# Graph attention layer followed by a two-layer hypergraph convolution, per graph

A Trainium2 kernel in Tile, and a series of changes to it. Each change is traced through the code, then its result is given.

Each graph passes through an 8-head attention layer and a hypergraph convolution, with F = 512, DH = 1024, KF = 4 and KH = 8. `Order` collects step functions with a place, sorts them by place and issues them; under `tc.manual_schedule()` every engine's queue and the sync DMA queue keep that order, and graph n starts at place n * `STEP`. The framework derives all semaphores from tile accesses, and a tile whose tag has no free slot waits until an earlier tile's last access. PSUM holds four one-bank `ps` slots and one four-bank `pa` slot. For the first `DIRECT` graphs `turn` transposes on TensorE through `ps`; later graphs go through DRAM (`send`, `fetch`) and 32x32 vector transposes.

## The inputs

The reference program's inputs, by name, type and shape:

~~~text
x: float32 [128, 128, 512]
adj: float32 [128, 128, 128]
L0_gnn_W: float32 [8, 512, 64]
L0_gnn_b: float32 [8, 64]
L0_gnn_a_self: float32 [8, 64]
L0_gnn_a_neigh: float32 [8, 64]
L1_gnn_W1: float32 [1024, 512]
L1_gnn_b1: float32 [1024]
L1_gnn_gamma: float32 [1024]
L1_gnn_beta: float32 [1024]
L1_gnn_W2: float32 [512, 1024]
L1_gnn_b2: float32 [512]
~~~

## The kernel

This version passes the check below.

~~~python
from contextlib import ExitStack
import concourse.bass as bass
import concourse.tile as tile
from concourse import mybir
from concourse.masks import make_identity
from concourse._compat import with_exitstack
F32 = mybir.dt.float32
AF = mybir.ActivationFunctionType
ALU = mybir.AluOpType
AX = mybir.AxisListType
P = 128
B = 32
NB = P // B
EPS = 1e-5
NEG_BIG = 1e10
SLOPE = 0.2
TINY = 1e-37
G = 2
STEP = 22.4
DIRECT = 4
class Order:
    def __init__(self):
        self.todo = []
    def at(self, place, fn, *args):
        self.todo.append((place, len(self.todo), fn, args))
    def issue(self):
        for _, _, fn, args in sorted(self.todo, key=lambda t: t[:2]):
            fn(*args)
@with_exitstack
def gat_then_hypergraph_kernel(
    ctx: ExitStack,
    tc: tile.TileContext,
    x: bass.AP,
    adj: bass.AP,
    w0: bass.AP,
    b0: bass.AP,
    a_self: bass.AP,
    a_neigh: bass.AP,
    w1t: bass.AP,
    b1: bass.AP,
    gamma: bass.AP,
    beta: bass.AP,
    w2t: bass.AP,
    b2: bass.AP,
    out: bass.AP,
):
    nc = tc.nc
    N, C, F = x.shape
    H, _, U = w0.shape
    DH = w1t.shape[1]
    KF = F // P
    KH = DH // P
    HB = H // 2
    FB = HB * U
    QH = H // 4
    E = 2 * HB
    U1 = U + 1
    const = ctx.enter_context(tc.tile_pool(name="const", bufs=1))
    io = ctx.enter_context(tc.tile_pool(name="io", bufs=8))
    wk = ctx.enter_context(tc.tile_pool(name="wk", bufs=2))
    dr = ctx.enter_context(tc.tile_pool(name="dr", bufs=2, space=bass.MemoryType.DRAM))
    gp = ctx.enter_context(tc.tile_pool(name="gp", bufs=2))
    sm = ctx.enter_context(tc.tile_pool(name="sm", bufs=4))
    ps = ctx.enter_context(tc.tile_pool(name="ps", bufs=4, space=bass.MemoryType.PSUM))
    pa = ctx.enter_context(tc.tile_pool(name="pa", bufs=1, space=bass.MemoryType.PSUM))
    ctx.enter_context(tc.manual_schedule())
    def psum(name):
        return ps.tile([P, 512], F32, tag="ps", name=name)
    def psum4(name):
        return pa.tile([P, 4, 512], F32, tag="pa", name=name)
    ident = const.tile([P, P], F32, name="ident")
    make_identity(nc, ident)
    neghalf = const.tile([P, 1], F32, name="neghalf")
    nc.gpsimd.memset(neghalf, -0.5)
    S = [dict() for _ in range(N)]
    SP = [dict() for _ in range(N // G)]
    def load_x(n):
        S[n]["xt"] = io.tile([P, F], F32, tag="xt", name=f"xt_{n}")
        nc.sync.dma_start(S[n]["xt"], x[n])
    def load_adj(g):
        s = SP[g]
        s["at"] = gp.tile([P, G, P], F32, tag="at", name=f"at_{g}")
        nc.sync.dma_start(s["at"], adj[g * G : (g + 1) * G].rearrange("n c e -> c n e"))
        s["w"] = gp.tile([P, G, P], F32, tag="w", name=f"w_{g}")
        nc.sync.dma_start(s["w"], adj[g * G : (g + 1) * G, 0, :].partition_broadcast(P))
    load_x(0)
    ROWS = (a_self, a_neigh, b0, b1, b2)
    rows = const.tile([1, 4 * F + DH], F32, name="rows")
    gb = const.tile([2 * KH, P], F32, name="gb")
    at_row = 0
    row_of = []
    for v in ROWS:
        flat = v.rearrange("h u -> (h u)") if len(v.shape) == 2 else v
        width = flat.shape[0]
        nc.scalar.dma_start(rows[:, at_row : at_row + width], flat.unsqueeze(0))
        row_of.append(at_row)
        at_row += width
    load_adj(0)
    w0_sb = const.tile([P, KF, 2, FB + E], F32, name="w0_sb")
    w1_sb = const.tile([P, KF, DH], F32, name="w1_sb")
    w2_sb = const.tile([P, KH, F], F32, name="w2_sb")
    def load_w0(k):
        for b in range(2):
            nc.sync.dma_start(
                w0_sb[:, k, b, 0:FB].rearrange("p (h u) -> p h u", h=HB),
                w0[b * HB : (b + 1) * HB, k * P : (k + 1) * P, :].rearrange(
                    "h p u -> p h u"
                ),
            )
    def load_w1():
        nc.sync.dma_start(w1_sb, w1t.rearrange("(k p) h -> p k h", p=P))
    def load_w2():
        nc.sync.dma_start(gb[0:KH], gamma.rearrange("(k p) -> k p", p=P))
        nc.sync.dma_start(gb[KH : 2 * KH], beta.rearrange("(k p) -> k p", p=P))
        nc.sync.dma_start(w2_sb, w2t.rearrange("(k p) o -> p k o", p=P))
    ones = const.tile([1, P], F32, name="ones")
    nc.vector.memset(ones, 1.0)
    b0_bc = const.tile([P, F], F32, name="b0_bc")
    b1_bc = const.tile([P, DH], F32, name="b1_bc")
    b2_bc = const.tile([P, F], F32, name="b2_bc")
    bw_bc = const.tile([P, F], F32, name="bw_bc")
    gbT = const.tile([P, 2 * KH], F32, name="gbT")
    gmean = const.tile([P, KH], F32, name="gmean")
    a_bc = [psum(f"a_bc_{t}") for t in range(2)]
    an_bc = wk.tile([P, F], F32, tag="h1", name="an_bc")
    def spread(out, at):
        nc.tensor.matmul(out, ones, rows[:, at : at + F], start=True, stop=True)
    def score_rows():
        for t in range(2):
            spread(a_bc[t], row_of[t])
        nc.scalar.copy(an_bc, a_bc[1])
    def score_weights(k):
        for t in range(2):
            prod = wk.tile([P, 2, FB], F32, tag=("v", "zT")[t], name=f"prod_{t}_{k}")
            (nc.vector, nc.gpsimd)[t].tensor_tensor(
                prod,
                w0_sb[:, k, :, 0:FB],
                (a_bc[0], an_bc)[t].rearrange("p (b c) -> p b c", b=2),
                ALU.mult,
            )
            nc.vector.tensor_reduce(
                w0_sb[:, k, :, FB + t * HB : FB + (t + 1) * HB],
                prod.rearrange("p b (h u) -> p b h u", u=U),
                AX.X,
                ALU.add,
            )
    def bias_rows(i, out):
        for q in range(out.shape[1] // F):
            t = psum(f"bias_{i}_{q}")
            spread(t, row_of[i] + q * F)
            nc.scalar.copy(out[:, q * F : (q + 1) * F], t)
    def turn_gb():
        t = psum("gb_ps")
        nc.tensor.transpose(t[:, 0 : 2 * KH], gb, ident[0 : 2 * KH, 0 : 2 * KH])
        nc.vector.tensor_copy(gbT, t[:, 0 : 2 * KH])
        nc.vector.tensor_scalar(gmean, gbT[:, 0:KH], 1.0 / DH, None, ALU.mult)
    EW = P + QH
    pads = []
    for i in range(2):
        pad = const.tile([P, 2 * EW], F32, name=f"pad_{i}")
        nc.vector.memset(pad, 0.0)
        nc.vector.memset(
            pad[:, 0:P].rearrange("p (q y) -> p q y", y=32)[:, :, QH : 2 * QH], 1.0
        )
        nc.vector.memset(
            pad[:, P : 2 * P].rearrange("p (q y) -> p q y", y=32)[:, :, 0:QH], 1.0
        )
        pads.append(pad)
    dh = const.tile([P, QH], F32, name="dh")
    iq = ident.rearrange("p (q y) -> p q y", y=32)
    for j in range(QH):
        nc.vector.tensor_reduce(
            dh[:, j : j + 1], iq[:, :, j : 2 * QH : QH], AX.XY, ALU.add
        )
    diag = const.tile([P, QH, P], F32, name="diag")
    nc.vector.tensor_copy(diag, dh.unsqueeze(2).to_broadcast([P, QH, P]))
    NF = 3
    feats = []
    for i in range(NF):
        t = const.tile([P, H, U1], F32, name=f"feats_{i}")
        nc.gpsimd.memset(t[:, :, U : U + 1], 1.0)
        feats.append(t)
    sw = {}
    def second_rows(key):
        sw[key] = psum(f"{key}_ps")
        col = gbT[:, KH : 2 * KH] if key == "bw" else gmean
        for k in range(KH):
            nc.tensor.matmul(
                sw[key],
                col[:, k : k + 1].to_broadcast([P, P]),
                w2_sb[:, k],
                start=(k == 0),
                stop=(k == KH - 1),
            )
        if key == "bw":
            nc.scalar.copy(bw_bc, sw["bw"])
    def second_weights():
        for k in range(KH):
            nc.vector.scalar_tensor_tensor(
                w2_sb[:, k], w2_sb[:, k], gbT[:, k : k + 1], sw["cm"], ALU.mult, ALU.subtract
            )
    def norm_stats(n, key, pieces):
        st = sm.tile([P, len(pieces), 6], F32, tag="st", name=f"st_{key}{n}")
        for j, piece in enumerate(pieces):
            nc.vector.bn_stats(st[:, j, :], piece)
        S[n]["st" + key] = st
    def norm_rstd(n, key):
        mv = sm.tile([P, 2], F32, tag="mv", name=f"mv_{key}{n}")
        nc.vector.bn_aggr(mv, S[n].pop("st" + key))
        ve = sm.tile([P, 1], F32, tag="ve", name=f"ve_{key}{n}")
        nc.gpsimd.tensor_scalar(ve, mv[:, 1:2], EPS, None, ALU.add)
        rstd = sm.tile([P, 1], F32, tag="rstd" + key, name=f"rstd_{key}{n}")
        nc.gpsimd.tensor_tensor(rstd, ve, neghalf, ALU.pow)
        S[n]["mv" + key], S[n]["rstd" + key] = mv, rstd
    def norm_relu(n, key, out, xt):
        mv, rstd = S[n].pop("mv" + key), S[n].pop("rstd" + key)
        nmr = sm.tile([P, 1], F32, tag="nmr" + key, name=f"nmr_{key}{n}")
        nc.gpsimd.tensor_scalar(nmr, mv[:, 0:1], -1.0, rstd, ALU.mult, ALU.mult)
        nc.scalar.activation(out, xt, AF.Relu, bias=nmr, scale=rstd)
    def blocks(n, rows):
        if n < DIRECT:
            return rows.rearrange("p (k b y) -> p k b y", b=NB, y=B)
        return rows.rearrange("p (b k y) -> p k b y", b=NB, y=B)
    def send(n, key, rows, k):
        S[n][key + "r"] = rows
        if n < DIRECT:
            return
        d = dr.tile([P, NB, k * B], F32, tag=key + "d", name=f"{key}d_{n}")
        S[n][key + "d"] = d
        nc.sync.dma_start(d, rows.rearrange("p (b c) -> p b c", b=NB))
    def fetch(n, key, k):
        if n < DIRECT:
            return
        d = S[n].pop(key + "d")
        m = wk.tile(
            [P, NB, k * B], F32, tag=key + "m", name=f"{key}m_{n}", bufs=2
        )
        S[n][key + "m"] = m
        for b in range(NB):
            nc.sync.dma_start(
                m[b * B : (b + 1) * B], d[:, b, :].rearrange("(a x) r -> x a r", x=B)
            )
    def turn(n, key, k, tag, bufs=2):
        rows = S[n].pop(key + "r")
        S[n][tag] = wk.tile([P, k, P], F32, tag=tag, name=f"{tag}_{n}", bufs=bufs)
        if n < DIRECT:
            for q in range(k // 4):
                t = psum(f"{key}t_{n}_{q}")
                for j in range(4):
                    at = (q * 4 + j) * P
                    nc.tensor.transpose(t[:, j * P : (j + 1) * P], rows[:, at : at + P], ident)
                half = S[n][tag][:, q * 4 : (q + 1) * 4, :].rearrange("p k c -> p (k c)")
                if q:
                    nc.scalar.copy(half, t)
                else:
                    nc.vector.tensor_copy(half, t)
            return
        nc.vector.transpose(
            S[n][tag].rearrange("p k (a x) -> p k a x", x=B),
            S[n].pop(key + "m").rearrange("p a (k y) -> p k a y", y=B),
        )
    def adj_masks(g):
        s = SP[g]
        s["neg"] = gp.tile([P, G, P], F32, tag="neg", name=f"neg_{g}")
        nc.gpsimd.tensor_scalar(s["neg"], s["at"], 1.0, NEG_BIG, ALU.subtract, ALU.mult)
        s["hm"] = gp.tile([P, G, P], F32, tag="hm", name=f"hm_{g}")
        nc.vector.tensor_scalar(s["hm"], s["at"], 0.0, None, ALU.not_equal)
        hw = s.pop("w")
        nc.vector.tensor_tensor(hw, s["hm"], hw, ALU.mult)
        deg = sm.tile([P, G], F32, tag="deg", name=f"deg_{g}")
        nc.vector.tensor_reduce(deg, hw, AX.X, ALU.add)
        pos = sm.tile([P, G], F32, tag="pos", name=f"pos_{g}")
        nc.vector.tensor_scalar(pos, deg, 0.0, None, ALU.is_gt)
        nc.vector.tensor_scalar(deg, deg, TINY, None, ALU.max)
        nc.vector.reciprocal(deg, deg)
        s["dn"] = gp.tile([P, G], F32, tag="dn", name=f"dn_{g}", bufs=8)
        nc.vector.tensor_tensor(s["dn"], deg, pos, ALU.mult)
    def adj_turn(g):
        s = SP[g]
        s["a_ps"] = psum(f"a_{g}")
        hm = s.pop("hm")
        for i in range(G):
            nc.tensor.transpose(s["a_ps"][:, i * P : (i + 1) * P], hm[:, i, :], ident)
    def adj_weigh(g):
        s = SP[g]
        a_v = s.pop("a_ps")[:, : G * P].rearrange("p (g c) -> p g c", g=G)
        s["hmT"] = gp.tile([P, G, P], F32, tag="hmT", name=f"hmT_{g}")
        nc.scalar.copy(s["hmT"], a_v)
        be = sm.tile([P, G], F32, tag="be", name=f"be_{g}")
        nc.vector.tensor_reduce(be, s["hmT"], AX.X, ALU.add)
        nc.vector.tensor_scalar(be, be, 1.0, None, ALU.max)
        nc.vector.reciprocal(be, be)
        s["hmb"] = gp.tile([P, G, P], F32, tag="hmb", name=f"hmb_{g}")
        for i in range(G):
            nc.vector.tensor_scalar(
                s["hmb"][:, i, :], s["hmT"][:, i, :], be[:, i : i + 1], None, ALU.mult
            )
    def adj_square(g):
        s = SP[g]
        s["k_ps"] = psum(f"k_{g}")
        hmT, hmb = s.pop("hmT"), s.pop("hmb")
        for i in range(G):
            nc.tensor.matmul(
                s["k_ps"][:, i * P : (i + 1) * P],
                hmT[:, i, :],
                hmb[:, i, :],
                start=True,
                stop=True,
            )
    def adj_keep(g):
        s = SP[g]
        s["kk"] = gp.tile([P, G, P], F32, tag="kk", name=f"kk_{g}", bufs=6)
        nc.scalar.copy(
            s["kk"].rearrange("p g c -> p (g c)"), s.pop("k_ps")[:, : G * P]
        )
    def relu_x(n):
        s = S[n]
        s["xn"] = wk.tile([P, F], F32, tag="xn", name=f"xn_{n}")
        norm_relu(
            n,
            "a",
            blocks(n, s["xn"]),
            s["xt"].rearrange("p (k b y) -> p k b y", k=KF, y=B),
        )
    def features(n):
        s = S[n]
        s["f"] = psum4(f"f_{n}")
        hT = s.pop("hT")
        for k in range(KF):
            for b in range(2):
                nc.tensor.matmul(
                    s["f"][:, b, 0 : FB + E],
                    hT[:, k, :],
                    w0_sb[:, k, b, :],
                    start=(k == 0),
                    stop=(k == KF - 1),
                )
    def keep_features(n):
        s = S[n]
        f = s.pop("f")
        pad = pads[n % 2]
        for t in range(2):
            nc.vector.tensor_copy(
                pad[:, t * EW : t * EW + P]
                .rearrange("p (b q y) -> p b q y", b=2, y=32)[:, :, :, 0:QH],
                f[:, 0:2, FB + t * HB : FB + (t + 1) * HB].rearrange(
                    "p b (q j) -> p b q j", j=QH
                ),
            )
        nc.vector.tensor_tensor(
            feats[n % NF].rearrange("p (b h) u -> p b h u", b=2)[:, :, :, 0:U],
            f[:, 0:2, 0:FB].rearrange("p b (h u) -> p b h u", u=U),
            b0_bc.rearrange("p (b h u) -> p b h u", b=2, u=U),
            ALU.add,
        )
    def turn_e(n):
        s = S[n]
        s["eT"] = psum(f"eT_{n}")
        pad = pads[n % 2]
        for t in range(2):
            nc.tensor.transpose(
                s["eT"][:, t * P : (t + 1) * P], pad[:, t * P : (t + 1) * P], ident
            )
    def keep_e(n):
        s = S[n]
        eT = s.pop("eT")
        s["lt"] = wk.tile([P, P], F32, tag="lt", bufs=1, name=f"lt_{n}")
        nc.scalar.copy(s["lt"], eT[:, 0:P])
        s["rt"] = wk.tile([P, QH, P], F32, tag="rt", bufs=1, name=f"rt_{n}")
        nc.vector.tensor_tensor(
            s["rt"], diag, eT[:, P : 2 * P].unsqueeze(1).to_broadcast([P, QH, P]), ALU.mult
        )
    def scores(n):
        s = S[n]
        s["d"] = psum4(f"d_{n}")
        lt, rt = s.pop("lt"), s.pop("rt")
        for q in range(4):
            rows = slice(32 * q, 32 * q + 2 * QH)
            nc.tensor.matmul(
                s["d"][:, q, 0 : QH * P],
                lt[rows, :],
                rt[rows].rearrange("k h j -> k (h j)"),
                start=True,
                stop=True,
            )
    def leaky(n):
        s = S[n]
        d = s.pop("d")[:, :, 0 : QH * P]
        s["sc"] = wk.tile([P, H, P], F32, tag="sc", name=f"sc_{n}")
        part = s["sc"].rearrange("p (q h) j -> p q (h j)", q=4)
        nc.scalar.mul(part, d, SLOPE)
        s["dp"] = d, part
    def leaky_max(n):
        d, part = S[n].pop("dp")
        nc.vector.tensor_tensor(part, d, part, ALU.max)
    def mask(n):
        s = S[n]
        neg = SP[n // G]["neg"][:, n % G : n % G + 1, :]
        nc.gpsimd.tensor_tensor(s["sc"], s["sc"], neg.to_broadcast([P, H, P]), ALU.add)
    def row_max(n):
        s = S[n]
        s["nmx"] = sm.tile([P, H], F32, tag="nmx", name=f"nmx_{n}")
        nc.vector.tensor_reduce(s["nmx"], s["sc"], AX.X, ALU.max, negate=True)
    def exps(n):
        s = S[n]
        nmx, sc = s.pop("nmx"), s.pop("sc")
        s["pp"] = wk.tile([P, H * P], F32, tag="pp", name=f"pp_{n}")
        for h in range(H):
            nc.scalar.activation(
                blocks(n, s["pp"])[:, h],
                sc[:, h, :].rearrange("p (b y) -> p b y", y=B),
                AF.Exp,
                bias=nmx[:, h : h + 1],
            )
    def attend(n):
        s = S[n]
        s["av"] = psum4(f"av_{n}")
        pT = s.pop("pT")
        for h in range(H):
            b, j = divmod(h, HB)
            nc.tensor.matmul(
                s["av"][:, b, j * U1 : (j + 1) * U1],
                pT[:, h, :],
                feats[n % NF][:, h, :],
                start=True,
                stop=True,
            )
    def add_attention(n):
        s = S[n]
        av = s.pop("av")[:, 0:2, 0 : HB * U1].rearrange("p b (h u) -> p b h u", u=U1)
        rsum = sm.tile([P, 2, HB], F32, tag="rsum", name=f"rsum_{n}")
        nc.vector.reciprocal(rsum, av[:, :, :, U])
        o = wk.tile([P, 2, HB, U], F32, tag="o", name=f"o_{n}", bufs=1)
        for b in range(2):
            nc.vector.scalar_tensor_tensor(
                o[:, b],
                av[:, b, :, 0:U],
                0.0,
                rsum[:, b, :].unsqueeze(2).to_broadcast([P, HB, U]),
                ALU.max,
                ALU.mult,
            )
        nc.gpsimd.tensor_tensor(
            s["xt"], s["xt"], o.rearrange("p b h u -> p (b h u)"), ALU.add
        )
    def relu_h(n):
        s = S[n]
        s["h1"] = wk.tile([P, F], F32, tag="h1", name=f"h1_{n}")
        norm_relu(n, "b", s["h1"], s["xt"])
    def first_conv(n):
        s = S[n]
        s["z"] = psum(f"z_{n}")
        for k in range(KF):
            nc.tensor.matmul(
                s["z"][:, k * P : (k + 1) * P],
                s["h1"][:, k * P : (k + 1) * P],
                SP[n // G]["kk"][:, n % G, :],
                start=True,
                stop=True,
            )
    def keep_z(n):
        s = S[n]
        s["zT"] = wk.tile([P, KF, P], F32, tag="zT", name=f"zT_{n}")
        nc.scalar.copy(s["zT"].rearrange("p k c -> p (k c)"), s.pop("z"))
    def residual(n):
        s = S[n]
        nc.gpsimd.tensor_tensor(s["xt"], s["xt"], s["h1"], ALU.add)
        nc.gpsimd.tensor_tensor(s["xt"], s["xt"], b2_bc, ALU.add)
    def hidden(n, q, part):
        s = S[n]
        if part == 0:
            s[f"u{q}"] = psum(f"u_{n}_{q}")
        for k in range(part * KF // 2, (part + 1) * KF // 2):
            nc.tensor.matmul(
                s[f"u{q}"],
                s["zT"][:, k, :],
                w1_sb[:, k, q * 512 : (q + 1) * 512],
                start=(k == 0),
                stop=(k == KF - 1),
            )
    def keep_hidden(n, q):
        s = S[n]
        cols = slice(q * 512, (q + 1) * 512)
        if q == 0:
            s["r"] = wk.tile([P, DH], F32, tag="r", name=f"r_{n}")
        a = wk.tile([P, 512], F32, tag="a", name=f"a_{n}_{q}")
        nc.vector.scalar_tensor_tensor(
            a,
            s.pop(f"u{q}"),
            SP[n // G]["dn"][:, n % G : n % G + 1],
            b1_bc[:, cols],
            ALU.mult,
            ALU.add,
        )
        nc.scalar.activation(
            blocks(n, s["r"])[:, q * 4 : (q + 1) * 4],
            a.rearrange("p (k b y) -> p k b y", k=4, y=B),
            AF.Relu,
        )
    def outward(n, ks):
        s = S[n]
        if 0 in ks:
            s["vp"] = psum(f"v_{n}")
        for k in ks:
            nc.tensor.matmul(
                s["vp"],
                s["rT"][:, k, :],
                w2_sb[:, k, :],
                start=(k == 0),
                stop=(k == KH - 1),
            )
    def keep_v(n):
        s = S[n]
        s["v"] = wk.tile([P, F], F32, tag="v", name=f"v_{n}")
        s.pop("mvc")
        nc.vector.scalar_tensor_tensor(
            s["v"], s.pop("vp"), s.pop("rstdc"), bw_bc, ALU.mult, ALU.add
        )
    def second_conv(n):
        s = S[n]
        s["y"] = psum(f"y_{n}")
        nc.tensor.matmul(
            s["y"], SP[n // G]["kk"][:, n % G, :], s.pop("v"), start=True, stop=True
        )
    def finish(n):
        s = S[n]
        nc.vector.scalar_tensor_tensor(
            s["xt"],
            s.pop("y"),
            SP[n // G]["dn"][:, n % G : n % G + 1],
            s["xt"],
            ALU.mult,
            ALU.add,
        )
        nc.sync.dma_start(out[n], s.pop("xt"))
    order = Order()
    order.at(-30, score_rows)
    for k in range(KF):
        order.at(-40 + k, load_w0, k)
        order.at(-12 + k, score_weights, k)
    order.at(-12, bias_rows, 2, b0_bc)
    order.at(45, turn_gb)
    order.at(2, load_w1)
    order.at(9.5, bias_rows, 3, b1_bc)
    order.at(9.6, bias_rows, 4, b2_bc)
    order.at(24, load_w2)
    order.at(50.1, second_rows, "bw")
    order.at(58.1, second_rows, "cm")
    order.at(59, second_weights)
    for n in range(N):
        t = n * STEP
        if n % G == 0:
            g = n // G
            if g:
                order.at(t - 41, load_adj, g)
            order.at(t - 19.2, adj_masks, g)
            order.at(t - 10.8, adj_turn, g)
            order.at(t - 3.5, adj_weigh, g)
            order.at(t + 11.6, adj_square, g)
            order.at(t + 12.1, adj_keep, g)
        if n > 0:
            order.at(t - 34, load_x, n)
        order.at(t - 22, lambda n: norm_stats(n, "a", [S[n]["xt"]]), n)
        order.at(t - 21.5, norm_rstd, n, "a")
        order.at(t - 15.3, relu_x, n)
        order.at(t - 14.3, lambda n: send(n, "x", S[n].pop("xn"), KF), n)
        order.at(t - 11.3, lambda n: fetch(n, "x", KF), n)
        order.at(t - 4.6, lambda n: turn(n, "x", KF, "hT"), n)
        order.at(t, features, n)
        order.at(t + 3.6, keep_features, n)
        order.at(t + 6.2, turn_e, n)
        order.at(t + 6.5, keep_e, n)
        order.at(t + 8.2, scores, n)
        order.at(t + 8.9, leaky, n)
        order.at(t + 10.0, leaky_max, n)
        order.at(t + 11.3, mask, n)
        order.at(t + 13.7, row_max, n)
        order.at(t + 15.0, exps, n)
        order.at(t + 17.7, lambda n: send(n, "p", S[n].pop("pp"), H), n)
        order.at(t + 20.6, lambda n: fetch(n, "p", H), n)
        t += STEP
        order.at(t + 8.4, lambda n: turn(n, "p", H, "pT"), n)
        order.at(t + 15, attend, n)
        order.at(t + 16.7, add_attention, n)
        order.at(t + 19.4, lambda n: norm_stats(n, "b", [S[n]["xt"]]), n)
        order.at(t + 20.2, norm_rstd, n, "b")
        order.at(t + 21.3, relu_h, n)
        t += STEP
        order.at(t - 0.2, residual, n)
        order.at(t + 3.6, first_conv, n)
        order.at(t + 4.5, keep_z, n)
        order.at(t + 6.4, hidden, n, 0, 0)
        order.at(t + 8.8, hidden, n, 0, 1)
        order.at(t + 10.5, keep_hidden, n, 0)
        order.at(t + 12.0, hidden, n, 1, 0)
        order.at(t + 13.5, hidden, n, 1, 1)
        order.at(t + 15.2, keep_hidden, n, 1)
        order.at(t + 18.4, lambda n: send(n, "r", S[n]["r"], KH), n)
        order.at(
            t + 17.1,
            lambda n: norm_stats(
                n,
                "c",
                [S[n]["r"][:, q * 512 : (q + 1) * 512] for q in range(2)],
            ),
            n,
        )
        order.at(t + 18, norm_rstd, n, "c")
        order.at(t + 21.5, lambda n: fetch(n, "r", KH), n)
        t += STEP
        order.at(t + 12.6, lambda n: turn(n, "r", KH, "rT", 3), n)
        order.at(t + 17, outward, n, range(6))
        t += STEP
        order.at(t + 4.4, outward, n, range(6, KH))
        order.at(t + 7.2, keep_v, n)
        order.at(t + 11.0, second_conv, n)
        order.at(t + 12.0, finish, n)
    order.issue()
def kernel(**inputs):
    import numpy as np
    import concourse.bacc as bacc
    from concourse.bass_utils import run_bass_kernel_spmd
    nc = bacc.Bacc("TRN2", target_bir_lowering=False, num_devices=1)
    given = [
        ("x", inputs["x"]),
        ("adj", inputs["adj"]),
        ("w0", inputs["L0_gnn_W"]),
        ("b0", inputs["L0_gnn_b"]),
        ("a_self", inputs["L0_gnn_a_self"]),
        ("a_neigh", inputs["L0_gnn_a_neigh"]),
        ("w1t", np.asarray(inputs["L1_gnn_W1"]).T),
        ("b1", inputs["L1_gnn_b1"]),
        ("gamma", inputs["L1_gnn_gamma"]),
        ("beta", inputs["L1_gnn_beta"]),
        ("w2t", np.asarray(inputs["L1_gnn_W2"]).T),
        ("b2", inputs["L1_gnn_b2"]),
    ]
    arrays, args = {}, []
    for name, a in given:
        a = np.ascontiguousarray(a)
        arrays[f"in_{name}"] = a
        args.append(
            nc.dram_tensor(
                f"in_{name}", a.shape, mybir.dt.from_np(a.dtype), kind="ExternalInput"
            ).ap()
        )
    out = nc.dram_tensor("out_0", arrays["in_x"].shape, F32, kind="ExternalOutput").ap()
    with tile.TileContext(nc) as tc:
        gat_then_hypergraph_kernel(tc, *args, out)
    r = run_bass_kernel_spmd(nc, [arrays], core_ids=[0])
    return r.results[0]["out_0"]
~~~

## The check

Each version is built for the chip and then run in the instruction-level simulator with its race detector on. The run must end, and the outputs must be finite and agree with the reference within bounds. A version can fail by a data race (a PSUM bank conflict among them), a semaphore race, a deadlock, NaN or inf, wrong values, a read of memory that it has not written, or a refusal by the build. The simulator fills memory that was never written with NaN and refuses most reads of bytes that still belong to an earlier tile. Tile gives a tile its slot at its first write; tiles of one tag take their slots in the order in which the code first writes them, while other ready work may be reordered; a deadlock over slots is found when the kernel is built.

## Change 1, to the kernel above

~~~diff
--- before.py
+++ after.py
@@ -95,6 +95,8 @@
         nc.scalar.dma_start(rows[:, at_row : at_row + width], flat.unsqueeze(0))
         row_of.append(at_row)
         at_row += width
+    nc.scalar.dma_start(gb[0:KH], gamma.rearrange("(k p) -> k p", p=P))
+    nc.scalar.dma_start(gb[KH : 2 * KH], beta.rearrange("(k p) -> k p", p=P))
     load_adj(0)
     w0_sb = const.tile([P, KF, 2, FB + E], F32, name="w0_sb")
     w1_sb = const.tile([P, KF, DH], F32, name="w1_sb")
@@ -110,8 +112,6 @@
     def load_w1():
         nc.sync.dma_start(w1_sb, w1t.rearrange("(k p) h -> p k h", p=P))
     def load_w2():
-        nc.sync.dma_start(gb[0:KH], gamma.rearrange("(k p) -> k p", p=P))
-        nc.sync.dma_start(gb[KH : 2 * KH], beta.rearrange("(k p) -> k p", p=P))
         nc.sync.dma_start(w2_sb, w2t.rearrange("(k p) o -> p k o", p=P))
     ones = const.tile([1, P], F32, name="ones")
     nc.vector.memset(ones, 1.0)
@@ -539,7 +539,7 @@
         order.at(-40 + k, load_w0, k)
         order.at(-12 + k, score_weights, k)
     order.at(-12, bias_rows, 2, b0_bc)
-    order.at(45, turn_gb)
+    order.at(-11.5, turn_gb)
     order.at(2, load_w1)
     order.at(9.5, bias_rows, 3, b1_bc)
     order.at(9.6, bias_rows, 4, b2_bc)
@@ -555,7 +555,7 @@
                 order.at(t - 41, load_adj, g)
             order.at(t - 19.2, adj_masks, g)
             order.at(t - 10.8, adj_turn, g)
-            order.at(t - 3.5, adj_weigh, g)
+            order.at(t - 10.4, adj_weigh, g)
             order.at(t + 11.6, adj_square, g)
             order.at(t + 12.1, adj_keep, g)
         if n > 0:
@@ -608,7 +608,7 @@
         order.at(t + 18, norm_rstd, n, "c")
         order.at(t + 21.5, lambda n: fetch(n, "r", KH), n)
         t += STEP
-        order.at(t + 12.6, lambda n: turn(n, "r", KH, "rT", 3), n)
+        order.at(t + 14.6, lambda n: turn(n, "r", KH, "rT", 3), n)
         order.at(t + 17, outward, n, range(6))
         t += STEP
         order.at(t + 4.4, outward, n, range(6, KH))
~~~

The change loads `gb` early on the scalar queue, transposes it at -11.5, moves `adj_weigh` up to just after `adj_turn`, and turns `rT` two units later. Two things are to be checked: whether `turn_gb` finds both halves of `gb` loaded and a free `ps` slot beside `a_bc`, and whether each `r` or `rm` tile is still read by `turn` before its slot is needed again.

The two `gb` loads now run in the setup code, before `order.issue()`, and each fills eight of the 16 partitions of `gb`. `turn_gb` at -11.5 reads all 16, so the recorded dependencies make its transpose wait for both. `score_rows` puts `a_bc` into two of the four `ps` slots; `nc.scalar.copy(an_bc, a_bc[1])` is the last reader of one, and `a_bc[0]` is read until -9. The bias row of -12, `gb_ps` and the `adj_turn` tile of -10.8 are each emptied by a copy; even held together beside `a_bc[0]` they make four. Outside `turn_gb`, `gbT` is first read at 50.1.

Let t = 22.4n. `keep_hidden` first writes `r` at t+55.3, `fetch` writes `rm` at t+66.3, and `turn` reads the one its graph uses at t+81.8. Both tags have two slots, wanted again by graph n+2 at t+100.1 and t+111.1, after that read. A direct `turn` takes two `ps` slots while only the second `u` tile of graph n+1 is live. `outward` starts at t+84.2, still after `turn`. Every wait points at earlier code.

Verdict: it passes the check.

Result: the version passed the check.

## Change 2, on top of change 1

~~~diff
--- before.py
+++ after.py
@@ -17,6 +17,9 @@
 TINY = 1e-37
 G = 2
 STEP = 22.4
+FILL = 11.0
+LEAD = 5 * (STEP - FILL)
+IO = 13
 DIRECT = 4
 class Order:
     def __init__(self):
@@ -174,17 +177,18 @@
         )
     diag = const.tile([P, QH, P], F32, name="diag")
     nc.vector.tensor_copy(diag, dh.unsqueeze(2).to_broadcast([P, QH, P]))
-    NF = 3
+    NF = 4
     feats = []
     for i in range(NF):
         t = const.tile([P, H, U1], F32, name=f"feats_{i}")
         nc.gpsimd.memset(t[:, :, U : U + 1], 1.0)
         feats.append(t)
     sw = {}
-    def second_rows(key):
-        sw[key] = psum(f"{key}_ps")
+    def second_rows(key, ks):
+        if 0 in ks:
+            sw[key] = psum(f"{key}_ps")
         col = gbT[:, KH : 2 * KH] if key == "bw" else gmean
-        for k in range(KH):
+        for k in ks:
             nc.tensor.matmul(
                 sw[key],
                 col[:, k : k + 1].to_broadcast([P, P]),
@@ -192,9 +196,8 @@
                 start=(k == 0),
                 stop=(k == KH - 1),
             )
-        if key == "bw":
-            nc.scalar.copy(bw_bc, sw["bw"])
     def second_weights():
+        nc.scalar.copy(bw_bc, sw["bw"])
         for k in range(KH):
             nc.vector.scalar_tensor_tensor(
                 w2_sb[:, k], w2_sb[:, k], gbT[:, k : k + 1], sw["cm"], ALU.mult, ALU.subtract
@@ -233,7 +236,7 @@
             return
         d = S[n].pop(key + "d")
         m = wk.tile(
-            [P, NB, k * B], F32, tag=key + "m", name=f"{key}m_{n}", bufs=2
+            [P, NB, k * B], F32, tag=key + "m", name=f"{key}m_{n}", bufs=1 + (key == "p")
         )
         S[n][key + "m"] = m
         for b in range(NB):
@@ -544,11 +547,13 @@
     order.at(9.5, bias_rows, 3, b1_bc)
     order.at(9.6, bias_rows, 4, b2_bc)
     order.at(24, load_w2)
-    order.at(50.1, second_rows, "bw")
-    order.at(58.1, second_rows, "cm")
-    order.at(59, second_weights)
+    order.at(50.1, second_rows, "bw", range(4))
+    order.at(54.1, second_rows, "bw", range(4, KH))
+    order.at(58.1, second_rows, "cm", range(4))
+    order.at(62.1, second_rows, "cm", range(4, KH))
+    order.at(66, second_weights)
     for n in range(N):
-        t = n * STEP
+        t = max(n * FILL, n * STEP - LEAD)
         if n % G == 0:
             g = n // G
             if g:
~~~

The change starts early graphs 11.0 apart, defines `IO`, raises `NF` to 4, splits `second_rows` in halves, and gives `xm` and `rm` one buffer. Two things are to be checked: whether the `feats` tile of a graph is read by `attend` before `keep_features` rewrites it, and whether the `xt` slots of `io` suffice for every `load_x` issued before the `finish` that frees one.

`keep_features(n)` writes `feats[n % NF]` at its start plus 3.6, and `attend` reads it at the start plus 37.4. The starts are 0, 11, 22, 33, 44, 55, 77.4, 99.8, 122.2, so graphs four apart lie at least 44 apart and the rewrite comes at least 47.6 after the older start. The read is issued first.

`IO` is defined, but the pool keeps `bufs=8`. Graphs 0 to 7 take all eight `xt` slots. `load_x(8)` stands at 122.2 - 34 = 88.2. The first slot is freed by `nc.sync.dma_start(out[n], s.pop("xt"))` in `finish(0)`, at 101.6. Both are on the sync queue, and the Trainium skill's "DMA: Bandwidth & Descriptors" says the issuing sequencer does the waiting, before dispatch. The load waits for the store, and the store stands behind the load.

A second circle begins at 88.3: graph 3's `r` needs graph 1's direct `turn` at 92.8, which finds all four `ps` slots held, two of them for scalar copies behind the blocked `r` write. The load's place comes first.

Verdict: it deadlocks.

Result: the version deadlocked.

~~~text
DeadlockException: Deadlock detected!
Tile xt_8_1120 (needed by I-1121, InstDMACopy from kernel.py::82) is waiting for a slot of tag 'xt' of pool 'io' (bufs=8); all of that tag's slots are held by xt_0_87, xt_1_148, xt_2_188, xt_3_243, xt_4_318, xt_5_395, xt_6_601, xt_7_878.
Tile r_3_1122 (needed by I-1125, InstActivation from kernel.py::498) is waiting for a slot of tag 'r' of pool 'wk' (bufs=2); all of that tag's slots are held by r_1_894, r_2_991.
Tile rt_1_0_1170 (needed by I-1171, InstMatmult from kernel.py::254) is waiting for a slot of tag 'ps' of pool 'ps' (bufs=4); all of that tag's slots are held by k_3_1134, u_3_1_1139, v_0_1074, z_4_1155.
If the tiles on a line above must be live at the same time, raise bufs= for their tag or give some of them another tag.
  line 653, in kernel: with tile.TileContext(nc) as tc:
~~~

## Change 3, on top of change 1

~~~diff
--- before.py
+++ after.py
@@ -17,6 +17,9 @@
 TINY = 1e-37
 G = 2
 STEP = 22.4
+FILL = 11.0
+LEAD = 5 * (STEP - FILL)
+IO = 13
 DIRECT = 4
 class Order:
     def __init__(self):
@@ -56,7 +59,7 @@
     E = 2 * HB
     U1 = U + 1
     const = ctx.enter_context(tc.tile_pool(name="const", bufs=1))
-    io = ctx.enter_context(tc.tile_pool(name="io", bufs=8))
+    io = ctx.enter_context(tc.tile_pool(name="io", bufs=IO))
     wk = ctx.enter_context(tc.tile_pool(name="wk", bufs=2))
     dr = ctx.enter_context(tc.tile_pool(name="dr", bufs=2, space=bass.MemoryType.DRAM))
     gp = ctx.enter_context(tc.tile_pool(name="gp", bufs=2))
@@ -174,17 +177,18 @@
         )
     diag = const.tile([P, QH, P], F32, name="diag")
     nc.vector.tensor_copy(diag, dh.unsqueeze(2).to_broadcast([P, QH, P]))
-    NF = 3
+    NF = 4
     feats = []
     for i in range(NF):
         t = const.tile([P, H, U1], F32, name=f"feats_{i}")
         nc.gpsimd.memset(t[:, :, U : U + 1], 1.0)
         feats.append(t)
     sw = {}
-    def second_rows(key):
-        sw[key] = psum(f"{key}_ps")
+    def second_rows(key, ks):
+        if 0 in ks:
+            sw[key] = psum(f"{key}_ps")
         col = gbT[:, KH : 2 * KH] if key == "bw" else gmean
-        for k in range(KH):
+        for k in ks:
             nc.tensor.matmul(
                 sw[key],
                 col[:, k : k + 1].to_broadcast([P, P]),
@@ -192,9 +196,8 @@
                 start=(k == 0),
                 stop=(k == KH - 1),
             )
-        if key == "bw":
-            nc.scalar.copy(bw_bc, sw["bw"])
     def second_weights():
+        nc.scalar.copy(bw_bc, sw["bw"])
         for k in range(KH):
             nc.vector.scalar_tensor_tensor(
                 w2_sb[:, k], w2_sb[:, k], gbT[:, k : k + 1], sw["cm"], ALU.mult, ALU.subtract
@@ -233,7 +236,7 @@
             return
         d = S[n].pop(key + "d")
         m = wk.tile(
-            [P, NB, k * B], F32, tag=key + "m", name=f"{key}m_{n}", bufs=2
+            [P, NB, k * B], F32, tag=key + "m", name=f"{key}m_{n}", bufs=1 + (key == "p")
         )
         S[n][key + "m"] = m
         for b in range(NB):
@@ -544,11 +547,13 @@
     order.at(9.5, bias_rows, 3, b1_bc)
     order.at(9.6, bias_rows, 4, b2_bc)
     order.at(24, load_w2)
-    order.at(50.1, second_rows, "bw")
-    order.at(58.1, second_rows, "cm")
-    order.at(59, second_weights)
+    order.at(50.1, second_rows, "bw", range(4))
+    order.at(54.1, second_rows, "bw", range(4, KH))
+    order.at(58.1, second_rows, "cm", range(4))
+    order.at(62.1, second_rows, "cm", range(4, KH))
+    order.at(66, second_weights)
     for n in range(N):
-        t = n * STEP
+        t = max(n * FILL, n * STEP - LEAD)
         if n % G == 0:
             g = n // G
             if g:
~~~

The change starts early graphs 11.0 apart, gives `io` 13 buffers and `feats` four tiles, splits `second_rows` in halves, and cuts `xm` and `rm` to one buffer. Two things are to be checked: whether `keep_hidden` can get an `r` slot while direct graphs await `turn`, without a cycle through the `ps` slots, and whether `second_weights` runs after both sums close and before `outward`.

`keep_hidden` first writes `r` at a graph's start plus 55.3, and a direct `turn` reads it at plus 81.8. Graphs 1, 2 and 3 start at 11, 22 and 33. At 88.3 graph 3's activation wants an `r` slot while graphs 1 and 2 hold both; graph 1's is freed by TensorE transposes at 92.8. The scalar queue stops there.

Ahead of those transposes TensorE fills four `ps` slots: `v` of graph 0 (84.2), `k` of pair 3 (89.0), the second `u` of graph 3 (89.8) and `z` of graph 4 (92.4). The Trainium skill's "PSUM — Partial Sum Buffer" calls the scalar and vector queues strict FIFO and matmuls in program order. `adj_keep` (89.5) and `keep_z` (93.3) sit behind the stopped activation. The vector read of `u` (93.0) sits behind `nc.vector.tensor_copy(half, t)` of graph 1's `turn`. `v` needs `outward` at 94.0, behind the transposes. The transposes want a fifth slot, so the circle closes.

`second_weights` at 66 follows the last "cm" matmuls at 62.1 and precedes `outward` at 84.2; that place is in order.

Verdict: it deadlocks.

Result: the version deadlocked.

~~~text
DeadlockException: Deadlock detected!
Tile r_3_1122 (needed by I-1125, InstActivation from kernel.py::498) is waiting for a slot of tag 'r' of pool 'wk' (bufs=2); all of that tag's slots are held by r_1_894, r_2_991.
Tile rt_1_0_1170 (needed by I-1171, InstMatmult from kernel.py::254) is waiting for a slot of tag 'ps' of pool 'ps' (bufs=4); all of that tag's slots are held by k_3_1134, u_3_1_1139, v_0_1074, z_4_1155.
If the tiles on a line above must be live at the same time, raise bufs= for their tag or give some of them another tag.
  line 653, in kernel: with tile.TileContext(nc) as tc:
~~~

## Change 4, on top of change 1

~~~diff
--- before.py
+++ after.py
@@ -17,6 +17,9 @@
 TINY = 1e-37
 G = 2
 STEP = 22.4
+FILL = 11.0
+LEAD = 5 * (STEP - FILL)
+IO = 13
 DIRECT = 4
 class Order:
     def __init__(self):
@@ -56,7 +59,7 @@
     E = 2 * HB
     U1 = U + 1
     const = ctx.enter_context(tc.tile_pool(name="const", bufs=1))
-    io = ctx.enter_context(tc.tile_pool(name="io", bufs=8))
+    io = ctx.enter_context(tc.tile_pool(name="io", bufs=IO))
     wk = ctx.enter_context(tc.tile_pool(name="wk", bufs=2))
     dr = ctx.enter_context(tc.tile_pool(name="dr", bufs=2, space=bass.MemoryType.DRAM))
     gp = ctx.enter_context(tc.tile_pool(name="gp", bufs=2))
@@ -174,17 +177,18 @@
         )
     diag = const.tile([P, QH, P], F32, name="diag")
     nc.vector.tensor_copy(diag, dh.unsqueeze(2).to_broadcast([P, QH, P]))
-    NF = 3
+    NF = 4
     feats = []
     for i in range(NF):
         t = const.tile([P, H, U1], F32, name=f"feats_{i}")
         nc.gpsimd.memset(t[:, :, U : U + 1], 1.0)
         feats.append(t)
     sw = {}
-    def second_rows(key):
-        sw[key] = psum(f"{key}_ps")
+    def second_rows(key, ks):
+        if 0 in ks:
+            sw[key] = psum(f"{key}_ps")
         col = gbT[:, KH : 2 * KH] if key == "bw" else gmean
-        for k in range(KH):
+        for k in ks:
             nc.tensor.matmul(
                 sw[key],
                 col[:, k : k + 1].to_broadcast([P, P]),
@@ -233,7 +237,7 @@
             return
         d = S[n].pop(key + "d")
         m = wk.tile(
-            [P, NB, k * B], F32, tag=key + "m", name=f"{key}m_{n}", bufs=2
+            [P, NB, k * B], F32, tag=key + "m", name=f"{key}m_{n}", bufs=1 + (key == "p")
         )
         S[n][key + "m"] = m
         for b in range(NB):
@@ -544,11 +548,13 @@
     order.at(9.5, bias_rows, 3, b1_bc)
     order.at(9.6, bias_rows, 4, b2_bc)
     order.at(24, load_w2)
-    order.at(50.1, second_rows, "bw")
-    order.at(58.1, second_rows, "cm")
-    order.at(59, second_weights)
+    order.at(50.1, second_rows, "bw", range(4))
+    order.at(54.1, second_rows, "bw", range(4, KH))
+    order.at(58.1, second_rows, "cm", range(4))
+    order.at(62.1, second_rows, "cm", range(4, KH))
+    order.at(66, second_weights)
     for n in range(N):
-        t = n * STEP
+        t = max(n * FILL, n * STEP - LEAD)
         if n % G == 0:
             g = n // G
             if g:
~~~

The change starts early graphs 11.0 apart, enlarges `io` and `feats`, cuts `xm` and `rm` to one buffer, and splits `second_rows` in halves, each "bw" call still ending in the copy. Two things are to be checked: whether `bw_bc` holds the complete sum when `keep_v` reads it, and whether `keep_hidden` can get an `r` slot while direct graphs await `turn`, without a cycle through the `ps` slots.

`second_rows("bw", range(4))` at 50.1 leaves a partial sum, and on hardware its `nc.scalar.copy(bw_bc, sw["bw"])` stores that; a synchronised read inside an accumulation group is allowed there. At 54.1 the second call adds k = 4 to 7 with `start` false, closes the group and copies all of `bw_bc` again. `keep_v(0)` reads it at 96.8, so it sees the complete sum.

Early starts are 11 apart, and `r` has two slots. Graph 3's activation writes `r` at 33 + 55.3 = 88.3, while graphs 1 and 2 still hold theirs; graph 1's direct `turn` comes at 11 + 81.8 = 92.8. The scalar engine stands still until TensorE runs that `turn`.

TensorE meanwhile has opened four `ps` tiles: graph 0's `v`, pair 3's `k`, graph 3's second `u`, graph 4's `z`. `k` and `z` wait for scalar copies behind the halted activation. `u` waits for a vector instruction at 93.0, behind the vector copy in graph 1's `turn`. `v` waits for matmuls at 94.0, behind that `turn` on TensorE. The transposes get no slot, `r` is never freed, and the kernel deadlocks.

Verdict: it deadlocks.

Result: the version deadlocked.

~~~text
DeadlockException: Deadlock detected!
Tile r_3_1123 (needed by I-1126, InstActivation from kernel.py::499) is waiting for a slot of tag 'r' of pool 'wk' (bufs=2); all of that tag's slots are held by r_1_895, r_2_992.
Tile rt_1_0_1171 (needed by I-1172, InstMatmult from kernel.py::255) is waiting for a slot of tag 'ps' of pool 'ps' (bufs=4); all of that tag's slots are held by k_3_1135, u_3_1_1140, v_0_1075, z_4_1156.
If the tiles on a line above must be live at the same time, raise bufs= for their tag or give some of them another tag.
  line 654, in kernel: with tile.TileContext(nc) as tc:
~~~

## Change 5, on top of change 1

~~~diff
--- before.py
+++ after.py
@@ -17,6 +17,9 @@
 TINY = 1e-37
 G = 2
 STEP = 22.4
+FILL = 11.0
+LEAD = 5 * (STEP - FILL)
+IO = 13
 DIRECT = 4
 class Order:
     def __init__(self):
@@ -56,7 +59,7 @@
     E = 2 * HB
     U1 = U + 1
     const = ctx.enter_context(tc.tile_pool(name="const", bufs=1))
-    io = ctx.enter_context(tc.tile_pool(name="io", bufs=8))
+    io = ctx.enter_context(tc.tile_pool(name="io", bufs=IO))
     wk = ctx.enter_context(tc.tile_pool(name="wk", bufs=2))
     dr = ctx.enter_context(tc.tile_pool(name="dr", bufs=2, space=bass.MemoryType.DRAM))
     gp = ctx.enter_context(tc.tile_pool(name="gp", bufs=2))
@@ -174,7 +177,7 @@
         )
     diag = const.tile([P, QH, P], F32, name="diag")
     nc.vector.tensor_copy(diag, dh.unsqueeze(2).to_broadcast([P, QH, P]))
-    NF = 3
+    NF = 4
     feats = []
     for i in range(NF):
         t = const.tile([P, H, U1], F32, name=f"feats_{i}")
@@ -233,7 +236,7 @@
             return
         d = S[n].pop(key + "d")
         m = wk.tile(
-            [P, NB, k * B], F32, tag=key + "m", name=f"{key}m_{n}", bufs=2
+            [P, NB, k * B], F32, tag=key + "m", name=f"{key}m_{n}", bufs=1 + (key == "p")
         )
         S[n][key + "m"] = m
         for b in range(NB):
~~~

The change gives `io` 13 buffers and `feats` four tiles, cuts `xm` and `rm` to one buffer, and defines `FILL` and `LEAD`, which set no place. Two things are to be checked: whether `turn` reads the single `rm` or `xm` tile before the next `fetch` must write it, and whether all pools together fit in a partition of SBUF.

`t = n * STEP` is untouched, so graphs stay 22.4 apart. The tags cut to one slot serve graphs from `DIRECT` = 4 on. `fetch(n, "r", KH)` writes `rm` at t+66.3; the previous graph's `turn` reads its `rm` at t-22.4+81.8 = t+59.4. `fetch(n, "x", KF)` writes `xm` at t-11.3; the previous `turn` stands at t-27.0. Both reads are issued before the write that reuses the slot, so for its slot each `fetch` waits only on earlier vector work. `r` still has two slots: it is written at t+55.3, and the `turn` two graphs back was at t+37.0.

In KiB per partition, `const` with four `feats` tiles of 2.03 takes 75.1, and `io` with 13 tiles of 2 takes 26. One buffer fewer of `xm` (2) and of `rm` (4) brings `wk` from 91.5 to 85.5. `gp` takes 18.25, and `sm`, with thirteen tags of four small tiles, 1.75. The sum is 206.6, inside the 208 or so that trn2 leaves usable. PSUM stays at eight banks: four for `ps` and four for `pa`.

Verdict: it passes the check.

Result: the version passed the check.

## Change 6, on top of change 5

~~~diff
--- before.py
+++ after.py
@@ -20,7 +20,6 @@
 FILL = 11.0
 LEAD = 5 * (STEP - FILL)
 IO = 13
-DIRECT = 4
 class Order:
     def __init__(self):
         self.todo = []
@@ -184,10 +183,11 @@
         nc.gpsimd.memset(t[:, :, U : U + 1], 1.0)
         feats.append(t)
     sw = {}
-    def second_rows(key):
-        sw[key] = psum(f"{key}_ps")
+    def second_rows(key, ks):
+        if 0 in ks:
+            sw[key] = psum(f"{key}_ps")
         col = gbT[:, KH : 2 * KH] if key == "bw" else gmean
-        for k in range(KH):
+        for k in ks:
             nc.tensor.matmul(
                 sw[key],
                 col[:, k : k + 1].to_broadcast([P, P]),
@@ -195,9 +195,8 @@
                 start=(k == 0),
                 stop=(k == KH - 1),
             )
-        if key == "bw":
-            nc.scalar.copy(bw_bc, sw["bw"])
     def second_weights():
+        nc.scalar.copy(bw_bc, sw["bw"])
         for k in range(KH):
             nc.vector.scalar_tensor_tensor(
                 w2_sb[:, k], w2_sb[:, k], gbT[:, k : k + 1], sw["cm"], ALU.mult, ALU.subtract
@@ -220,20 +219,11 @@
         nmr = sm.tile([P, 1], F32, tag="nmr" + key, name=f"nmr_{key}{n}")
         nc.gpsimd.tensor_scalar(nmr, mv[:, 0:1], -1.0, rstd, ALU.mult, ALU.mult)
         nc.scalar.activation(out, xt, AF.Relu, bias=nmr, scale=rstd)
-    def blocks(n, rows):
-        if n < DIRECT:
-            return rows.rearrange("p (k b y) -> p k b y", b=NB, y=B)
-        return rows.rearrange("p (b k y) -> p k b y", b=NB, y=B)
     def send(n, key, rows, k):
-        S[n][key + "r"] = rows
-        if n < DIRECT:
-            return
         d = dr.tile([P, NB, k * B], F32, tag=key + "d", name=f"{key}d_{n}")
         S[n][key + "d"] = d
-        nc.sync.dma_start(d, rows.rearrange("p (b c) -> p b c", b=NB))
+        nc.sync.dma_start(d, rows.rearrange("p b k y -> p b (k y)"))
     def fetch(n, key, k):
-        if n < DIRECT:
-            return
         d = S[n].pop(key + "d")
         m = wk.tile(
             [P, NB, k * B], F32, tag=key + "m", name=f"{key}m_{n}", bufs=1 + (key == "p")
@@ -244,20 +234,7 @@
                 m[b * B : (b + 1) * B], d[:, b, :].rearrange("(a x) r -> x a r", x=B)
             )
     def turn(n, key, k, tag, bufs=2):
-        rows = S[n].pop(key + "r")
         S[n][tag] = wk.tile([P, k, P], F32, tag=tag, name=f"{tag}_{n}", bufs=bufs)
-        if n < DIRECT:
-            for q in range(k // 4):
-                t = psum(f"{key}t_{n}_{q}")
-                for j in range(4):
-                    at = (q * 4 + j) * P
-                    nc.tensor.transpose(t[:, j * P : (j + 1) * P], rows[:, at : at + P], ident)
-                half = S[n][tag][:, q * 4 : (q + 1) * 4, :].rearrange("p k c -> p (k c)")
-                if q:
-                    nc.scalar.copy(half, t)
-                else:
-                    nc.vector.tensor_copy(half, t)
-            return
         nc.vector.transpose(
             S[n][tag].rearrange("p k (a x) -> p k a x", x=B),
             S[n].pop(key + "m").rearrange("p a (k y) -> p k a y", y=B),
@@ -318,11 +295,11 @@
         )
     def relu_x(n):
         s = S[n]
-        s["xn"] = wk.tile([P, F], F32, tag="xn", name=f"xn_{n}")
+        s["xn"] = wk.tile([P, NB, KF, B], F32, tag="xn", name=f"xn_{n}")
         norm_relu(
             n,
             "a",
-            blocks(n, s["xn"]),
+            s["xn"].rearrange("p b k y -> p k b y"),
             s["xt"].rearrange("p (k b y) -> p k b y", k=KF, y=B),
         )
     def features(n):
@@ -407,10 +384,10 @@
     def exps(n):
         s = S[n]
         nmx, sc = s.pop("nmx"), s.pop("sc")
-        s["pp"] = wk.tile([P, H * P], F32, tag="pp", name=f"pp_{n}")
+        s["pp"] = wk.tile([P, NB, H, B], F32, tag="pp", name=f"pp_{n}")
         for h in range(H):
             nc.scalar.activation(
-                blocks(n, s["pp"])[:, h],
+                s["pp"][:, :, h, :],
                 sc[:, h, :].rearrange("p (b y) -> p b y", y=B),
                 AF.Exp,
                 bias=nmx[:, h : h + 1],
@@ -485,7 +462,7 @@
         s = S[n]
         cols = slice(q * 512, (q + 1) * 512)
         if q == 0:
-            s["r"] = wk.tile([P, DH], F32, tag="r", name=f"r_{n}")
+            s["r"] = wk.tile([P, NB, KH, B], F32, tag="r", name=f"r_{n}")
         a = wk.tile([P, 512], F32, tag="a", name=f"a_{n}_{q}")
         nc.vector.scalar_tensor_tensor(
             a,
@@ -496,7 +473,7 @@
             ALU.add,
         )
         nc.scalar.activation(
-            blocks(n, s["r"])[:, q * 4 : (q + 1) * 4],
+            s["r"][:, :, q * 4 : (q + 1) * 4, :].rearrange("p b k y -> p k b y"),
             a.rearrange("p (k b y) -> p k b y", k=4, y=B),
             AF.Relu,
         )
@@ -543,15 +520,17 @@
         order.at(-12 + k, score_weights, k)
     order.at(-12, bias_rows, 2, b0_bc)
     order.at(-11.5, turn_gb)
-    order.at(2, load_w1)
+    order.at(-6, load_w1)
     order.at(9.5, bias_rows, 3, b1_bc)
     order.at(9.6, bias_rows, 4, b2_bc)
-    order.at(24, load_w2)
-    order.at(50.1, second_rows, "bw")
-    order.at(58.1, second_rows, "cm")
-    order.at(59, second_weights)
+    order.at(9.7, load_w2)
+    order.at(30.1, second_rows, "bw", range(4))
+    order.at(34.1, second_rows, "bw", range(4, KH))
+    order.at(38.1, second_rows, "cm", range(4))
+    order.at(42.1, second_rows, "cm", range(4, KH))
+    order.at(46, second_weights)
     for n in range(N):
-        t = n * STEP
+        t = max(n * FILL, n * STEP - LEAD)
         if n % G == 0:
             g = n // G
             if g:
@@ -604,7 +583,10 @@
             lambda n: norm_stats(
                 n,
                 "c",
-                [S[n]["r"][:, q * 512 : (q + 1) * 512] for q in range(2)],
+                [
+                    S[n]["r"][:, q * 2 : (q + 1) * 2].rearrange("p b k y -> p (b k y)")
+                    for q in range(2)
+                ],
             ),
             n,
         )
~~~

The change removes the direct transposes so every graph goes through DRAM, starts early graphs 11.0 apart, and moves the second-layer weight work earlier in halves. Two things are to be checked: whether a `fetch` into the single `rm` slot waits only on a `turn` needing nothing queued behind it, and whether the block layout of `xn`, `pp` and `r` matches what `send`, `turn` and `norm_stats` expect.

`fetch(n, "r", KH)` stands at t+66.3, and the previous graph's `turn`, 11 earlier, at t+70.8. For graphs 1 to 5 the sync queue therefore stops until turns at 81.8, 92.8, 103.8, 114.8 and 125.8. Behind the stopped fetches, up to those turns, stand pair 4's adjacency (read at 103.0), graph 7's `xm` (95.2), graph 9's `xt` (122.6), graph 8's `xm` (117.6) and the stores of graphs 0 to 2. No step up to the awaited `turn` reads any of these. That `turn` reads an `rm` fetched in front, and `r` is freed by `send` at t+63.2, also in front. From graph 6 on, `turn` comes first.

`xn`, `pp` and `r` are stored as [b, k, y], and `send` flattens them to `p b (k y)`. `fetch` places source row 32a+x at partition 32b+x, and the 32x32 transposes put column 128k+32b+y on partition 32b+y. That is the transpose `features`, `attend` and `outward` read. Each `norm_stats` piece covers 2 x 8 x 32 = 512 contiguous values, and mean and variance ignore their order.

Verdict: it passes the check.

Result: the version passed the check.

## Change 7, on top of change 1

~~~diff
--- before.py
+++ after.py
@@ -265,15 +265,15 @@
         nc.gpsimd.tensor_scalar(s["neg"], s["at"], 1.0, NEG_BIG, ALU.subtract, ALU.mult)
         s["hm"] = gp.tile([P, G, P], F32, tag="hm", name=f"hm_{g}")
         nc.vector.tensor_scalar(s["hm"], s["at"], 0.0, None, ALU.not_equal)
-        hw = s.pop("w")
-        nc.vector.tensor_tensor(hw, s["hm"], hw, ALU.mult)
+        hw = gp.tile([P, G, P], F32, tag="hw", name=f"hw_{g}")
+        nc.vector.tensor_tensor(hw, s["hm"], s.pop("w"), ALU.mult)
         deg = sm.tile([P, G], F32, tag="deg", name=f"deg_{g}")
         nc.vector.tensor_reduce(deg, hw, AX.X, ALU.add)
         pos = sm.tile([P, G], F32, tag="pos", name=f"pos_{g}")
         nc.vector.tensor_scalar(pos, deg, 0.0, None, ALU.is_gt)
         nc.vector.tensor_scalar(deg, deg, TINY, None, ALU.max)
         nc.vector.reciprocal(deg, deg)
-        s["dn"] = gp.tile([P, G], F32, tag="dn", name=f"dn_{g}", bufs=8)
+        s["dn"] = gp.tile([P, G], F32, tag="dn", name=f"dn_{g}", bufs=4)
         nc.vector.tensor_tensor(s["dn"], deg, pos, ALU.mult)
     def adj_turn(g):
         s = SP[g]
~~~

The change writes the masked weights of `adj_masks` to a new tile `hw` instead of in place over `w`, and cuts `dn` from eight buffers to four. Two things are to be checked: whether the added `hw` buffers fit in SBUF beside the other pools, and whether four `dn` slots cover every pair between `adj_masks` and the last `finish` that reads it.

`hw` adds one tag of two 1 KiB tiles to `gp`, and four fewer `dn` tiles of 32 bytes save 0.125 KiB, so `gp` goes from 18.25 to 20.125 KiB. Ahead of it stand `const` with 73.1, `io` with 16 and `wk` with 91.5, together 180.6 of about 208. The 27.4 left cover `gp`, and about 7 KiB remain for `sm`, which needs 1.75. `hw` is read last by `nc.vector.tensor_reduce(deg, hw, AX.X, ALU.add)` in the same call, so its slot is free long before the pair after next wants it. `w` is read once and released there.

Let t be the start of pair g; pairs lie 44.8 apart. `adj_masks(g)` writes `dn` at t-19.2. Its readers are `keep_hidden` and `finish`, and the last is `finish` of the pair's second graph, at t+22.4+101.6 = t+124. With four slots, pair g reuses the slot of pair g-4, whose last read stands at t-179.2+124 = t-55.2. That is ahead of t-19.2 in issue order, so no write of `dn` waits on later code.

Verdict: it passes the check.

Result: the version passed the check.

## Change 8, on top of change 5

~~~diff
--- before.py
+++ after.py
@@ -20,7 +20,6 @@
 FILL = 11.0
 LEAD = 5 * (STEP - FILL)
 IO = 13
-DIRECT = 4
 class Order:
     def __init__(self):
         self.todo = []
@@ -184,10 +183,11 @@
         nc.gpsimd.memset(t[:, :, U : U + 1], 1.0)
         feats.append(t)
     sw = {}
-    def second_rows(key):
-        sw[key] = psum(f"{key}_ps")
+    def second_rows(key, ks):
+        if 0 in ks:
+            sw[key] = psum(f"{key}_ps")
         col = gbT[:, KH : 2 * KH] if key == "bw" else gmean
-        for k in range(KH):
+        for k in ks:
             nc.tensor.matmul(
                 sw[key],
                 col[:, k : k + 1].to_broadcast([P, P]),
@@ -195,9 +195,8 @@
                 start=(k == 0),
                 stop=(k == KH - 1),
             )
-        if key == "bw":
-            nc.scalar.copy(bw_bc, sw["bw"])
     def second_weights():
+        nc.scalar.copy(bw_bc, sw["bw"])
         for k in range(KH):
             nc.vector.scalar_tensor_tensor(
                 w2_sb[:, k], w2_sb[:, k], gbT[:, k : k + 1], sw["cm"], ALU.mult, ALU.subtract
@@ -220,20 +219,11 @@
         nmr = sm.tile([P, 1], F32, tag="nmr" + key, name=f"nmr_{key}{n}")
         nc.gpsimd.tensor_scalar(nmr, mv[:, 0:1], -1.0, rstd, ALU.mult, ALU.mult)
         nc.scalar.activation(out, xt, AF.Relu, bias=nmr, scale=rstd)
-    def blocks(n, rows):
-        if n < DIRECT:
-            return rows.rearrange("p (k b y) -> p k b y", b=NB, y=B)
-        return rows.rearrange("p (b k y) -> p k b y", b=NB, y=B)
     def send(n, key, rows, k):
-        S[n][key + "r"] = rows
-        if n < DIRECT:
-            return
         d = dr.tile([P, NB, k * B], F32, tag=key + "d", name=f"{key}d_{n}")
         S[n][key + "d"] = d
-        nc.sync.dma_start(d, rows.rearrange("p (b c) -> p b c", b=NB))
+        nc.sync.dma_start(d, rows.rearrange("p b k y -> p b (k y)"))
     def fetch(n, key, k):
-        if n < DIRECT:
-            return
         d = S[n].pop(key + "d")
         m = wk.tile(
             [P, NB, k * B], F32, tag=key + "m", name=f"{key}m_{n}", bufs=1 + (key == "p")
@@ -244,20 +234,7 @@
                 m[b * B : (b + 1) * B], d[:, b, :].rearrange("(a x) r -> x a r", x=B)
             )
     def turn(n, key, k, tag, bufs=2):
-        rows = S[n].pop(key + "r")
         S[n][tag] = wk.tile([P, k, P], F32, tag=tag, name=f"{tag}_{n}", bufs=bufs)
-        if n < DIRECT:
-            for q in range(k // 4):
-                t = psum(f"{key}t_{n}_{q}")
-                for j in range(4):
-                    at = (q * 4 + j) * P
-                    nc.tensor.transpose(t[:, j * P : (j + 1) * P], rows[:, at : at + P], ident)
-                half = S[n][tag][:, q * 4 : (q + 1) * 4, :].rearrange("p k c -> p (k c)")
-                if q:
-                    nc.scalar.copy(half, t)
-                else:
-                    nc.vector.tensor_copy(half, t)
-            return
         nc.vector.transpose(
             S[n][tag].rearrange("p k (a x) -> p k a x", x=B),
             S[n].pop(key + "m").rearrange("p a (k y) -> p k a y", y=B),
@@ -318,11 +295,11 @@
         )
     def relu_x(n):
         s = S[n]
-        s["xn"] = wk.tile([P, F], F32, tag="xn", name=f"xn_{n}")
+        s["xn"] = wk.tile([P, NB, KF, B], F32, tag="xn", name=f"xn_{n}")
         norm_relu(
             n,
             "a",
-            blocks(n, s["xn"]),
+            s["xn"].rearrange("p b k y -> p k b y"),
             s["xt"].rearrange("p (k b y) -> p k b y", k=KF, y=B),
         )
     def features(n):
@@ -367,9 +344,9 @@
     def keep_e(n):
         s = S[n]
         eT = s.pop("eT")
-        s["lt"] = wk.tile([P, P], F32, tag="lt", bufs=1, name=f"lt_{n}")
+        s["lt"] = wk.tile([P, P], F32, tag="lt", name=f"lt_{n}")
         nc.scalar.copy(s["lt"], eT[:, 0:P])
-        s["rt"] = wk.tile([P, QH, P], F32, tag="rt", bufs=1, name=f"rt_{n}")
+        s["rt"] = wk.tile([P, QH, P], F32, tag="rt", name=f"rt_{n}")
         nc.vector.tensor_tensor(
             s["rt"], diag, eT[:, P : 2 * P].unsqueeze(1).to_broadcast([P, QH, P]), ALU.mult
         )
@@ -407,10 +384,10 @@
     def exps(n):
         s = S[n]
         nmx, sc = s.pop("nmx"), s.pop("sc")
-        s["pp"] = wk.tile([P, H * P], F32, tag="pp", name=f"pp_{n}")
+        s["pp"] = wk.tile([P, NB, H, B], F32, tag="pp", name=f"pp_{n}")
         for h in range(H):
             nc.scalar.activation(
-                blocks(n, s["pp"])[:, h],
+                s["pp"][:, :, h, :],
                 sc[:, h, :].rearrange("p (b y) -> p b y", y=B),
                 AF.Exp,
                 bias=nmx[:, h : h + 1],
@@ -433,7 +410,7 @@
         av = s.pop("av")[:, 0:2, 0 : HB * U1].rearrange("p b (h u) -> p b h u", u=U1)
         rsum = sm.tile([P, 2, HB], F32, tag="rsum", name=f"rsum_{n}")
         nc.vector.reciprocal(rsum, av[:, :, :, U])
-        o = wk.tile([P, 2, HB, U], F32, tag="o", name=f"o_{n}", bufs=1)
+        o = wk.tile([P, 2, HB, U], F32, tag="o", name=f"o_{n}")
         for b in range(2):
             nc.vector.scalar_tensor_tensor(
                 o[:, b],
@@ -485,7 +462,7 @@
         s = S[n]
         cols = slice(q * 512, (q + 1) * 512)
         if q == 0:
-            s["r"] = wk.tile([P, DH], F32, tag="r", name=f"r_{n}")
+            s["r"] = wk.tile([P, NB, KH, B], F32, tag="r", name=f"r_{n}")
         a = wk.tile([P, 512], F32, tag="a", name=f"a_{n}_{q}")
         nc.vector.scalar_tensor_tensor(
             a,
@@ -496,7 +473,7 @@
             ALU.add,
         )
         nc.scalar.activation(
-            blocks(n, s["r"])[:, q * 4 : (q + 1) * 4],
+            s["r"][:, :, q * 4 : (q + 1) * 4, :].rearrange("p b k y -> p k b y"),
             a.rearrange("p (k b y) -> p k b y", k=4, y=B),
             AF.Relu,
         )
@@ -543,15 +520,17 @@
         order.at(-12 + k, score_weights, k)
     order.at(-12, bias_rows, 2, b0_bc)
     order.at(-11.5, turn_gb)
-    order.at(2, load_w1)
+    order.at(-6, load_w1)
     order.at(9.5, bias_rows, 3, b1_bc)
     order.at(9.6, bias_rows, 4, b2_bc)
-    order.at(24, load_w2)
-    order.at(50.1, second_rows, "bw")
-    order.at(58.1, second_rows, "cm")
-    order.at(59, second_weights)
+    order.at(9.7, load_w2)
+    order.at(30.1, second_rows, "bw", range(4))
+    order.at(34.1, second_rows, "bw", range(4, KH))
+    order.at(38.1, second_rows, "cm", range(4))
+    order.at(42.1, second_rows, "cm", range(4, KH))
+    order.at(46, second_weights)
     for n in range(N):
-        t = n * STEP
+        t = max(n * FILL, n * STEP - LEAD)
         if n % G == 0:
             g = n // G
             if g:
@@ -604,7 +583,10 @@
             lambda n: norm_stats(
                 n,
                 "c",
-                [S[n]["r"][:, q * 512 : (q + 1) * 512] for q in range(2)],
+                [
+                    S[n]["r"][:, q * 2 : (q + 1) * 2].rearrange("p b k y -> p (b k y)")
+                    for q in range(2)
+                ],
             ),
             n,
         )
~~~

The change sends every graph through DRAM, starts early graphs 11.0 apart, moves the second-layer weight work earlier, and gives `lt`, `rt` and `o` two buffers each. Two things are to be checked: whether a `fetch` into the single `rm` slot waits only on a `turn` needing nothing queued behind it, and whether all pools together fit in a partition of SBUF.

`fetch(n, "r", KH)` is issued at t+66.3, and `rm` has one slot. For graphs 1 to 5, starting 11 apart, the freeing `turn` of the previous graph stands at t+70.8, later in the order. That `turn` runs on the vector queue from an `rm` fetched in front. The sync entries inside those gaps are one adjacency load, one `xt` load, two `xm` fetches and three stores. None of their data is read before the awaited `turn`: graph 7's `xm`, for one, is fetched at 88.5 and read at 95.2, while that `turn` is at 92.8. No circle arises.

In KiB per partition, `const` takes 75.1 and `io` 13 x 2 = 26. `wk` in the version it starts from takes 85.5; dropping `bufs=1` gives `lt`, `rt` and `o` the pool's default of two, adding 0.5, 1 and 2, so 89. These three pools sum to 190.1, and of about 208 usable under 18 remain. `gp`, allocated next, needs 12 for six two-buffer tags, 6 for `kk` and 0.25 for `dn`: 18.25. It does not fit, and the build refuses the pool.

Verdict: the build refuses it.

Result: the version was refused by the build.

~~~text
ValueError: Not enough space for pool "gp" with 18.25 kb per partition, max_allocated=0 in MemoryType.SB. There was 17.75 kb per partition left
  Pool allocated at kernel.py:64
  line 634, in kernel: gat_then_hypergraph_kernel(tc, *args, out)
~~~
